# A change to a kernel

A Trainium2 kernel in raw Bass. Each change is traced through the code before it is run; then its result is given, and at the end why.

## The inputs

The reference program's inputs, by name, type and shape:

~~~text
x: float32 [12500, 32]
src: int32 [400000]
dst: int32 [400000]
edge_attr_10: float32 [400000, 10]
edge_attr_3: float32 [400000, 3]
edge_attr_32: float32 [400000, 32]
edge_weight: float32 [400000]
L1_gnn_u: float32 [1, 4]
L1_gnn_m1_g1: float32 [64]
L1_gnn_m1_b1: float32 [64]
L1_gnn_m1_w1: float32 [64, 64]
L1_gnn_m1_c1: float32 [64]
L1_gnn_m1_g2: float32 [64]
L1_gnn_m1_b2: float32 [64]
L1_gnn_m1_w2: float32 [64, 64]
L1_gnn_m1_c2: float32 [64]
L1_gnn_m1_g3: float32 [64]
L1_gnn_m1_b3: float32 [64]
L1_gnn_m1_w3: float32 [64, 64]
L1_gnn_m1_c3: float32 [64]
L1_gnn_m2_g1: float32 [96]
L1_gnn_m2_b1: float32 [96]
L1_gnn_m2_w1: float32 [96, 96]
L1_gnn_m2_c1: float32 [96]
L1_gnn_m2_g2: float32 [96]
L1_gnn_m2_b2: float32 [96]
L1_gnn_m2_w2: float32 [96, 96]
L1_gnn_m2_c2: float32 [96]
L1_gnn_m2_g3: float32 [96]
L1_gnn_m2_b3: float32 [96]
L1_gnn_m2_w3: float32 [96, 32]
L1_gnn_m2_c3: float32 [32]
L2_gnn_w: float32 [4, 32, 32]
L2_gnn_fc_w: float32 [1, 64]
L2_gnn_fc_b: float32 [1]
L2_gnn_bias: float32 [32]
L3_gnn_fc1_w1: float32 [10, 16]
L3_gnn_fc1_w2: float32 [16, 512]
L3_gnn_fc2_w1: float32 [10, 16]
L3_gnn_fc2_w2: float32 [16, 384]
~~~

## The kernel

This version passes the check below. Parts that the changes do not touch are left out, as marked.

~~~python
from contextlib import ExitStack
import numpy as np
import concourse.bass as bass
from concourse import mybir
P = 128
T = 5
SLOTS = 5
N, E, F = 12500, 400000, 32
NB = -(-N // P)
NP = NB * P
GROUPS = E // (P * T)
ITERS = GROUPS // SLOTS
# ... lines 13 to 21 left out
AX = mybir.AxisListType
EPS = 1e-5
SPAN = 16
STRIPS = 3
VT = 294
VR = VT * P
SCAN = VT // STRIPS
LONG = STRIPS * P
assert VR >= NP + E // SPAN and SCAN * STRIPS == VT and SCAN <= P
ONE, FULL = 1, 16
# ... lines 32 to 41 left out
def rep(ap, axis, n):
    a = ap.unsqueeze(axis)
    shape = list(a.shape)
    shape[axis] = n
    return a.broadcast_to(shape)
def cut(ap, **sizes):
    return ap.rearrange("p (t w) -> p t w", **sizes)
# ... lines 49 to 66 left out
HALF_WINDOWS = 2 * NB
HALF_P = P // 2
WIDE = F + 1
SPLIT = 100
QUARTERS, QE = 4, T * P // 4
def first_hot(nc, m, g, j):
    return nc.vector.tensor_tensor(cut(m["onehot"][j][:, :], t=T), rep(m["keys"][:, bass.ds(T * g, T)], 2, P),
                                   rep(m["ps"][RAMP_BANK][:, 0:P], 1, T), ALU.is_equal)
def further_hot(nc, m, g, k):
    return nc.vector.scalar_tensor_tensor(cut(m["onehot_more"][:, :], t=T), rep(m["keys"][:, bass.ds(T * g, T)], 2, P),
                                          m["starts"][:, bass.ds(k, 1)], rep(m["ps"][RAMP_BANK][:, 0:P], 1, T),
                                          ALU.subtract, ALU.is_equal)
# ... lines 79 to 81 left out
    first = nc.s_assert_within(word & 255, 0, HALF_WINDOWS - 1, skip_runtime_bounds_check_because="a half window's number")
    n = nc.s_assert_within((word >> 8) & 127, 1, NB, skip_runtime_bounds_check_because="a group has one visit or more")
    further = nc.s_assert_within(word >> 15, 0, GROUPS * NB, skip_runtime_bounds_check_because="at most NB visits each")
    return first, n, further
def sums_done(nc, dve, m, s, last="added"):
    _, n, further = half_window_of(nc, dve, m, s, GROUPS - 1)
    before = further + GROUPS - 1
    dve.wait_ge(s[last], ONE + before + n)
def split_visits_dve(nc, dve, m, s, g, acc, width):
    first, n, further = half_window_of(nc, dve, m, s, g)
    before = further + g
    def add(k, at):
        dve.wait_ge(s["summed"], ONE + before + k + 1)
        dve.wait_ge(s["gained"], ONE + before + k)
        nc.vector.tensor_reduce(m["joined"][:, :], m["ps"][7][:, 0:PIECES * width].rearrange("p (k w) -> p w k", k=PIECES), AX.X, ALU.add
                                ).then_inc(s["added"], 1)
        dve.wait_ge(s["added"], ONE + before + k + 1)
        block = acc[:, bass.ds(at * width, width)]
        nc.vector.tensor_tensor(block, block, m["joined"][:, :], ALU.add).then_inc(s["gained"], 1)
# ... lines 101 to 105 left out
    _, n, further = half_window_of(nc, pe, m, s, g)
    before = further + g
# ... lines 108 to 110 left out
            mm = nc.tensor.matmul(m["ps"][7][:, 0:width], hot[:, t * P:(t + 1) * P], rows[:, t, :],
                                  start=t == 0, stop=t == T - 1)
# ... lines 113 to 118 left out
    odd, to = m["acc"], m["acc_moved"]
# ... lines 120 to 139 left out
def key_row_of(m, g, rows="key_rows"):
# ... lines 141 to 171 left out
                link(nc.vector.tensor_copy(before, m["ps"][5][0:GC, c:c + 1]))
# ... lines 173 to 194 left out
                nc.tensor.transpose(m["ps"][c][0:GC, 0:P], m["least"][:, cols], m["ident"][:, :])
                mm = nc.tensor.transpose(m["ps"][c][0:GC, P:2 * P], m["most"][:, cols], m["ident"][:, :])
            mm.then_inc(s["turned"], 1)
            pe.wait_ge(s["counted"], ONE + 1)
            nc.tensor.matmul(m["ps"][5][0:GC, 0:SLOTS], m["before"][0:GC, 0:GC], m["wide"][0:GC, :], start=True, stop=True)
            nc.tensor.matmul(m["ps"][6][0:GC, 0:SLOTS], m["ones"][0:GC, 0:GC], m["wide"][0:GC, :],
                             start=True, stop=True).then_inc(s["prefixed"], 1)
# ... lines 202 to 217 left out
                mm = nc.tensor.transpose(m["ps"][k][0:width, (i % 4) * P:(i % 4 + 1) * P], m["keys"][:, i * P:i * P + width],
                                         m["ident"][:, :])
# ... lines 220 to 225 left out
        to = m["rows_turned"][:, 4 * P * k:4 * P * (k + 1)]
# ... lines 227 to 307 left out
            nc.vector.tensor_scalar(m["before"][:, :], m["ramp"][:, :], m["part"][:, :], None, ALU.is_gt)
# ... lines 309 to 333 left out
                nc.tensor.matmul(m["ps"][k][:, 0:T * F], m["zeros"][:, :], m["zero_row"][:, 0:T * F], start=True, stop=False,
                                 skip_group_check=True)
            nc.tensor.matmul(m["ps"][3][:, 0:T * NB], m["zeros"][:, :], m["zero_row"][:, 0:T * NB], start=True, stop=False,
                             skip_group_check=True)
# ... lines 338 to 340 left out
                    pe.sem_inc(s["going"], 1)
                    for t in range(T):
                        mm = nc.tensor.matmul(m["ps"][3][:, t * NB:(t + 1) * NB], m["hot_low"][j][:, t * P:(t + 1) * P],
                                              m["hot_high"][j][:, t * NB:(t + 1) * NB],
                                              start=False, stop=False, skip_group_check=True)
                    mm.then_inc(s["counted"][j], 1)
                    pe.wait_ge(s["squared"], ONE + SLOTS * i + j + 1)
                    nc.tensor.matmul(m["ps"][1][:, 0:T * F], m["ones"][:, :], m["attr"][j][:, :],
                                     start=False, stop=False, skip_group_check=True)
                    nc.tensor.matmul(m["ps"][2][:, 0:T * F], m["ones"][:, :], m["attr_square"][j][:, :],
                                     start=False, stop=False, skip_group_check=True).then_inc(s["attr_used"][j], 1)
            nc.tensor.matmul(m["ps"][3][:, 0:T * NB], m["zeros"][:, :], m["zero_row"][:, 0:T * NB], start=False, stop=True,
                             skip_group_check=True).then_inc(s["histogram"], 1)
# ... lines 354 to 359 left out
        self.nc, self.m, self.s, self.per, self.first = nc, m, s, RANKED[stage], RANKED_FROM[stage]
        self.look, self.ramp = m["ps"][look_bank][:, 0:T * NB], ramp
    def at(self, i, n):
        return self.per * i + n
# ... lines 364 to 389 left out
        pe.sem_inc(s["going"], 1)
        for t in range(T):
            mm = nc.tensor.matmul(m["ps"][2 + t // 4][:, t % 4 * P:(t % 4 + 1) * P], m["hot_low"][n][:, t * P:(t + 1) * P],
                                  m["ident_half"][:, :], start=True, stop=True)
# ... lines 394 to 408 left out
        pe.sem_inc(s["going"], 1)
# ... lines 410 to 415 left out
            mm = nc.tensor.matmul(m["ps"][COUNT_BANK][:, wide], m["hot_low"][n][:, tile], m["hot_high"][n][:, wide],
                                  start=False, stop=False, skip_group_check=True)
# ... lines 418 to 430 left out
def stage_convolve(nc, m, s):
    W = F + 1
# ... lines 433 to 437 left out
        pe.sem_inc(s["going"], 1)
        for q in range(QUARTERS):
            rows = slice(32 * q, 32 * q + EMB)
            mm = nc.tensor.matmul(m["ps"][0][32 * q:32 * q + 2 * K16, 0:QE], m["w_hidden"][rows, :], m["emb"][j][rows, :], start=True, stop=True)
# ... lines 442 to 472 left out
            link(nc.vector.tensor_copy(m["ps"][RAMP_BANK][:, 0:P], m["ramp"][:, :]))
# ... lines 474 to 517 left out
            nc.tensor.matmul(m["ps"][COUNT_BANK][:, 0:T * NB], m["ident"][:, :], m["base"][:, :], start=True, stop=False,
                             skip_group_check=True)
# ... lines 520 to 551 left out
                sp.sem_inc(s["going_sp"], 1)
# ... lines 553 to 578 left out
                    pool.sem_inc(s["going"], 1)
# ... lines 580 to 586 left out
CHUNK = 500
# ... lines 588 to 618 left out
            link(nc.vector.tensor_copy(total, m["ps"][1][:, 0:NB]))
# ... lines 620 to 777 left out
XA = F + HEADS
# ... lines 779 to 800 left out
def stage_edges_second(nc, m, s):
    W = H + 1
# ... lines 803 to 974 left out
def stage_nodes(nc, m, s):
    W = H + 1
# ... lines 977 to 1137 left out
def stage_attention_tables(nc, m, s):
    with nc.Block() as block:
# ... lines 1140 to 1201 left out
        def _(dve):
# ... lines 1203 to 1246 left out
            turned = m["ps"][4][:, 0:STRIPS * SCAN].rearrange("p (c q) -> p q c", q=SCAN)
# ... lines 1248 to 1254 left out
            rest = m["left"][:, :].rearrange("p (b c) -> p b c", c=XA)
            pieces = m["row_pieces"][:, :].rearrange("p (b k c) -> p b k c", k=PIECES, c=XA)
# ... lines 1257 to 1260 left out
def stage_attention_scatter(nc, m, s):
    OWN = PIECES * XA
    OF_BANK = ((0, 3), (3, T))
    banks = lambda j, k: m["ps"][2 * (j % 3) + k]
    owned = lambda j, t: banks(j, t // 3)[:, (t % 3) * OWN:(t % 3 + 1) * OWN]
    of_window = lambda w: m["row_pieces"][:, bass.ds(w * OWN, OWN)]
    def turned_further_dve(dve, i, j):
        _, n, further = half_window_of(nc, dve, m, s, SLOTS * i + j)
# ... lines 1269 to 1285 left out
    def own_pe(pe, i, j):
        g = SLOTS * i + j
        first, n, further = half_window_of(nc, pe, m, s, g)
# ... lines 1289 to 1358 left out
def stage_attention_weigh(nc, m, s):
# ... lines 1360 to 1366 left out
    def weigh(eng, j, first, last):
        v, first, last = first // SPAN, first % SPAN, (last - 1) % SPAN + 1
# ... lines 1369 to 1401 left out
    with nc.Block() as block:
# ... lines 1403 to 1411 left out
        def _(pool):
            def owns(i, j):
# ... lines 1414 to 1416 left out
                for v in range(VG):
                    nc.gpsimd.indirect_dma_start(
                        out=m["own"][j][:, v * HEADS:(v + 1) * HEADS], out_offset=None, in_=m["own_dram"],
                        in_offset=bass.IndirectOffsetOnAxis(ap=m["source_now"][j][:, v:v + 1], axis=0),
                    ).then_inc(s["own_in"][j], 16)
            def part(i, j):
# ... lines 1423 to 1553 left out
def stage_attention_unite(nc, m, s):
    W = HF + HEADS
# ... lines 1556 to 1571 left out
    def add_dve(dve, i, j):
        n = VSLOTS * i + j
        dve.wait_ge(s["summed"], ONE + n + 1)
        for v in range(VG):
# ... lines 1576 to 1578 left out
            blocks = m["acc"][:, bass.ds(b * W, 2 * W)]
# ... lines 1580 to 1592 left out
    with nc.Block() as block:
# ... lines 1594 to 1610 left out
        def _(dve):
# ... lines 1612 to 1623 left out
            acc = m["acc"][:, 0:NB * W].rearrange("p (b w) -> p b w", w=W)
# ... lines 1625 to 1676 left out
U8, K16 = 8, 16
# ... lines 1678 to 1681 left out
ST = 5 * U8
TP_BEHIND, TP_AHEAD = 3, 2
def turn_words_dve(nc, link, m):
    window, words, first, visits = m["window"][0:1, :], m["turn_words"][0:1, :], m["row_first"][0:1, :], m["row_visits"][0:1, :]
# ... lines 1686 to 1696 left out
def stage_directions(nc, m, s):
    with nc.Block() as block:
        @block.sync
        def _(sp):
# ... lines 1701 to 1704 left out
            for c in range(3):
                to = slice((c + 1) * P, (c + 2) * P)
# ... lines 1707 to 1710 left out
            for dotted in range(2):
                for u in range(U8):
                    rows = m["w_second"][K16 * u:K16 * (u + 1), 4 * U8 * dotted:4 * U8 * (dotted + 1)]
                    for k in range(2):
                        part = m["conv_w2"][:, (1 - k) * P:(2 - k) * P].rearrange("k (o e n) -> k o e n", e=2, n=U8)[:, :, dotted, u]
                        sp.dma_start(rows[:, k * U8:(k + 1) * U8], part, allow_slow_non_contiguous=True).then_inc(s["weights"], 16)
                    part = m["conv_w2"][:, 256 + 64 * dotted:320 + 64 * dotted].rearrange("k (o n) -> k o n", n=U8)[:, :, u]
# ... lines 1718 to 1726 left out
        def _(dve):
# ... lines 1728 to 1732 left out
            to = m["tmp"][:, :].rearrange("p (b f) -> p b f", f=F)
# ... lines 1734 to 1742 left out
            for k in range(PIECES):
                piece = m["x_pieces"][:, :].rearrange("p (b e k w) -> p b e k w", e=4, k=PIECES, w=U8)[:, :, :, k, :]
                piece, rest = (v.rearrange("p b e w -> p (b e) w") for v in (piece, left))
# ... lines 1746 to 1754 left out
            dve.wait_ge(s["weights"], 16 * (8 + 6 * U8))
# ... lines 1756 to 1773 left out
HALVES = ((0, 3 * P), (3 * P, 2 * P))
def stage_tensor_product(nc, m, s):
    W = F
    CHUNKS = 4
    blocks = lambda: m["u"][:, :].rearrange("p (t b w) -> p t b w", t=T, b=4)
    axes = lambda j: m["axes"][j][:, :].rearrange("p (t c) -> p t c", c=3)
    columns = lambda half: slice(HALVES[half][0], sum(HALVES[half]))
    bank_pair = lambda at, width: m["banks"][:, at * 512:(at + 2) * 512].rearrange("p (k e) -> p k e", k=2)[:, :, 0:width]
# ... lines 1782 to 1788 stand in the diff
        return [ROUNDS * r + 1 + k for k in range(ROUNDS)]
    def at(i, j, off):
        return i + (j + off) // SLOTS, (j + off) % SLOTS
    def there(i, j, off):
        return not isinstance(i, int) or 0 <= SLOTS * i + j + off < GROUPS
    def hot(g, k):
        return nc.vector.scalar_tensor_tensor(cut(m["onehot_more"][:, :], t=T), rep(m["keys"][:, bass.ds(T * g, T)], 2, P),
                                              m["starts"][:, bass.ds(k, 1)], rep(m["ramp"][:, :], 1, T), ALU.subtract, ALU.is_equal)
    def words_of(eng, g):
        eng.sem_inc(s["windows"], 1)
        word = eng.value_load(m["window"][32:33, bass.ds(g, 1)], min_val=0, max_val=2 ** 30)
        block = lambda v: nc.s_assert_within(v, 0, HALF_WINDOWS - 1, skip_runtime_bounds_check_because="a half window's number")
        visits = lambda v: nc.s_assert_within(v, 0, NB, skip_runtime_bounds_check_because="a group's visits")
        return block(word & 255), visits((word >> 15) & 127), block(word >> 22), visits((word >> 8) & 127)
    def turn_words(eng, i, j):
        g = SLOTS * i + j
        if isinstance(i, int) and not 0 <= g < GROUPS:
# ... lines 1806 to 1816 stand in the diff
        if again:
            sp.wait_ge(s["gated"], ONE + g - SLOTS + 1)
        sp.dma_start(m["key_row"][j % 3][:, :], key_row_of(m, g, "dst_rows")).then_inc(s["key_in"][j], 16)
        sp.dma_start(m["axes"][j][:, :], m["dirs_dram"][:, bass.ds(g * 3 * T, 3 * T)]).then_inc(s["axes_in"][j], 16)
        sp.dma_start(m["strength"][j][:, :], m["edge_weight"][:, bass.ds(g * T, T)]).then_inc(s["axes_in"][j], 16)
        if again:
            sp.wait_ge(s["doubled"], ONE + CHUNKS * (g - SLOTS + 1))
        for k, name in enumerate(("h1", "h2")):
# ... lines 1825 to 1845 stand in the diff
    def act_outputs(act, i, j, half):
        act.wait_ge(s["contracted"], ONE + 2 * (SLOTS * i + j) + half + 1)
        nc.scalar.copy(m["outputs"][:, columns(half)], m["ps"][1][:, 0:HALVES[half][1]]).then_inc(s["outputs_out"], 1)
# ... lines 1849 to 1851 left out
    def act_units(act, i, j, half):
        act.wait_ge(s["unit_sums"], ONE + 2 * (SLOTS * i + j) + half + 1)
        nc.scalar.copy(m["units"][half][:, :], m["ps"][1][:, 0:HALVES[half][1]]).then_inc(s["units_out"], 1)
    def act_turn(act, i, j):
# ... lines 1856 to 1862 left out
            act_outputs(act, *at(i, j, -1), 1)
        if there(i, j, -2):
# ... lines 1865 to 1890 stand in the diff
            dve.wait_ge(s["hidden_in"][j], 32 * (i + 1))
        for pair in range(2):
            dve.wait_ge(s["brackets"], ONE + CHUNKS * (SLOTS * i + j) + 2 * half + pair + 1)
            nc.vector.tensor_tensor(m["first"][2 * half + pair][:, :].rearrange("p (k e) -> p k e", k=2), bank_pair(4 + 2 * pair, width),
                                    rep(m["h1"][j][:, columns(half)], 1, 2), ALU.mult).then_inc(s["weighted"], 1)
# ... lines 1896 to 1902 left out
    def dve_totals(dve, i, j):
# ... lines 1904 to 1907 left out
        summed = cut(m["summed"][:, :], t=T)
        dve.wait_ge(s["returned"], ONE + g + 1)
        dve.wait_ge(s["prepared"], ONE + (min(g + 4, GROUPS) if isinstance(i, int) else g + 4))
        nc.vector.tensor_tensor(along, out[:, :, 1:4, 0:K16], rep(r, 3, K16), ALU.mult).then_inc(s["along"], 1)
        nc.vector.tensor_tensor(vectors, rep(out[:, :, 0, K16:K16 + U8], 2, 3), rep(r, 3, U8), ALU.mult).then_inc(s["vector_parts"], 1)
        dve.wait_ge(s["along"], ONE + g + 1)
        nc.vector.tensor_reduce(summed, along.rearrange("p t c w -> p t w c"), AX.X, ALU.add).then_inc(s["totalled"], 1)
        dve.wait_ge(s["vector_parts"], ONE + g + 1)
        nc.vector.tensor_tensor(vectors, vectors, out[:, :, 1:4, K16:K16 + U8], ALU.add).then_inc(s["vectored"], 1)
        dve.wait_ge(s["totalled"], ONE + g + 1)
        nc.vector.tensor_tensor(cut(m["unbounded"][:, :], t=T), summed, out[:, :, 0, 0:K16], ALU.add).then_inc(s["summed_up"], 1)
# ... lines 1919 to 1924 left out
    def dve_rows(dve, i, j):
# ... lines 1926 to 1929 left out
        nc.vector.tensor_tensor(rows[:, :, K16:ST].rearrange("p t (w c) -> p t c w", c=3),
                                m["vectors"][:, :].rearrange("p (t c w) -> p t c w", t=T, c=3),
                                rep(rows[:, :, 0:U8], 2, 3), ALU.mult).then_inc(s["edge_rows"], 1)
    def dve_turned_further(dve, i, j, n):
        def turned(k):
            return nc.vector.tensor_scalar(m["turned_more"][:, :], m["key_row"][j % 3][:, :], m["part_at"][:, k], None, ALU.is_equal)
        with dve.If(n > 1):
            _, visits, further = half_window_of(nc, dve, m, s, SLOTS * i + j)
            dve.wait_ge(s["key_in"][j], 16 * (i + 1))
            turned(slice(1, 2)).then_inc(s["more_turned"], 1)
            with dve.If(visits > 2), dve.Fori(2, visits) as k:
                dve.wait_ge(s["more_owned"], ONE + further + k - 1)
                turned(bass.ds(k, 1)).then_inc(s["more_turned"], 1)
            dve.wait_ge(s["more_owned"], ONE + further + visits - 1)
            dve.sem_inc(s["going_dve"], 1)
# ... lines 1945 to 1970 stand in the diff
        if there(i, j, 0):
            dve_first(dve, i, j, 0)
# ... lines 1973 to 1981 stand in the diff
            dve_first(dve, i, j, 1)
        if there(i, j, -3):
# ... lines 1984 to 1986 left out
            dve_rows(dve, *at(i, j, -2))
        if there(i, j, 0):
# ... lines 1989 to 1994 stand in the diff
        for chunk in range(CHUNKS):
            if chunk % 2 == 0 and not (isinstance(i, int) and g == 0):
# ... lines 1997 to 2000 left out
            if chunk % 2:
                mm.then_inc(s["brackets"], 1)
    def pe_units(pe, i, j, half):
# ... lines 2004 to 2007 left out
        for chunk in range(CHUNKS):
            if chunk % 2 == 0:
                pe.wait_ge(s["weighted"], ONE + CHUNKS * g + 2 * half + chunk // 2 + 1)
# ... lines 2011 to 2014 left out
    def pe_spread(pe, i, j, half):
        g = SLOTS * i + j
        pe.wait_ge(s["units_out"], ONE + 2 * g + half + 1)
        for chunk in range(CHUNKS):
            if chunk % 2 == 0 and not (isinstance(i, int) and g == GROUPS - 1 and half == 1):
                pe.wait_ge(s["weighted"], ONE + CHUNKS * g + 2 * half + chunk // 2 + 3)
# ... lines 2021 to 2040 left out
    def pe_turn_inputs(pe, i, j, half):
        g = SLOTS * i + j
        pe.wait_ge(s["prepared"], ONE + g + 1)
        pe.wait_ge(s["flipped"], ONE + 2 * g + half)
        first, width = HALVES[half]
        for t in range(width // P):
            mm = nc.tensor.transpose(m["ps"][0][:, t * P:(t + 1) * P], m["u"][:, first + t * P:first + (t + 1) * P], m["ident"][:, :])
        mm.then_inc(s["turned"], 1)
    def pe_return(pe, i, j):
        g = SLOTS * i + j
        pe.wait_ge(s["outputs_out"], ONE + 2 * g + 2)
        pe.wait_ge(s["summed_up"], ONE + g)
        for t in range(T):
            mm = nc.tensor.transpose(m["ps"][2 + t // 4][:, t % 4 * P:(t % 4 + 1) * P], m["outputs"][:, t * P:(t + 1) * P], m["ident"][:, :])
# ... lines 2055 to 2069 stand in the diff
            pe.wait_ge(s["first_added"], ONE + SLOTS * i + j + 1)
            if not (isinstance(i, int) and SLOTS * i + j == GROUPS - 1):
                pe.wait_ge(s["summed_up"], ONE + SLOTS * i + j + 2)
# ... lines 2073 to 2079 stand in the diff
        of_block = lambda b: m["x_pieces"][:, bass.ds(b * OWN, OWN)]
        pe.wait_ge(s["turned_in"][j], 16 * (i + 1))
        if not (isinstance(i, int) and g == 0):
            pe.wait_ge(s["flipped"], ONE + 2 * g)
        pe.sem_inc(s["going"], 1)
        for t in range(T):
            mm = nc.tensor.matmul(owned(t), m["hot_turned"][j % 3][:, t * P:(t + 1) * P], of_block(first), start=t == 0, stop=True,
                                  skip_group_check=True)
        mm.then_inc(s["owned"], 1)
    def pe_own_further(pe, i, j, n):
        g = SLOTS * i + j
        of_block = lambda b: m["x_pieces"][:, bass.ds(b * OWN, OWN)]
        with pe.If(n > 1):
            begin, visits, further = half_window_of(nc, pe, m, s, g)
            with pe.Fori(1, visits) as k:
                b = nc.s_assert_within(begin + k, 0, HALF_WINDOWS - 1, skip_runtime_bounds_check_because="visits end in the last window")
                pe.wait_ge(s["more_turned"], ONE + further + k)
                pe.sem_inc(s["going"], 1)
# ... lines 2098 to 2100 left out
                mm.then_inc(s["more_owned"], 1)
# ... lines 2102 to 2130 left out
        if there(i, j, 2):
            pe_own_further(pe, *at(i, j, 2), n_ahead)
    with nc.Block() as block:
# ... lines 2134 to 2143 stand in the diff
            sp.wait_ge(s["finished"], ONE + 1)
            sp.dma_start(m["out"], m["x"][:, :]).then_inc(s["stored"], 16)
# ... lines 2146 to 2161 stand in the diff
            act_turn(act, -1, SLOTS - 1)
            for j in range(SLOTS):
                act_turn(act, 0, j)
# ... lines 2165 to 2173 left out
        @block.vector
        def _(dve):
            nc.vector.memset(m["acc"][:, :], 0.0).then_inc(s["added_up"], 1)
# ... lines 2177 to 2182 stand in the diff
            with dve.Fori(0, (ITERS - 2) // ROUNDS) as r:
                for i in rounds_of(r):
                    for j in range(SLOTS):
                        dve_turn(dve, i, j)
            for j in range(SLOTS):
                dve_turn(dve, ITERS - 1, j)
# ... lines 2189 to 2196 stand in the diff
            link(nc.vector.tensor_tensor(m["x"][:, :], m["x"][:, :], m["acc"][:, 0:NB * W], ALU.add))
            dve.wait_ge(s["halves_in"], 32)
            link(nc.vector.tensor_tensor(m["x"][:, :], m["x"][:, :], m["tmp"][:, :], ALU.add))
            layer_norm(nc, dve, link, s, 1, cubed(m["x"]), cubed(m["tmp"]), m["mean"][:, :], m["root"][:, :])
            nc.vector.nop().then_inc(s["finished"], 1)
        @block.tensor
        def _(pe):
            first, n, _ = half_window_of(nc, pe, m, s, 0)
# ... lines 2205 to 2217 left out
def build(nc, d):
    with ExitStack() as ctx:
# ... lines 2220 to 2232 left out
        def sb(name, cols, dt=F32, parts=P, into=None):
            t = (into or ctx).enter_context(nc.sbuf_tensor(f"{name}_{nc.next_id()}", [parts, cols], dt))
            m[name] = t
            return t
        def hot_tiles(scope, dt, n=SLOTS):
            sb("keys", COLS, into=scope); sb("onehot_more", T * P, dt, into=scope)
            m["onehot"] = [scope.enter_context(nc.sbuf_tensor(f"onehot_{nc.next_id()}", [P, T * P], dt)) for k in range(n)]
# ... lines 2240 to 2261 left out
        m["banks"] = ctx.enter_context(nc.psum_tensor("banks", [P, 8 * 512], F32))
# ... lines 2263 to 2275 left out
        with ExitStack() as scope:
# ... lines 2277 to 2298 left out
            with ExitStack() as turns:
# ... lines 2300 to 2310 left out
                with ExitStack() as inner:
                    m["rows"] = [inner.enter_context(nc.sbuf_tensor(f"rows{j}", [P, T * SPLIT], BF16)) for j in range(SLOTS)]
                    m["index"] = [inner.enter_context(nc.sbuf_tensor(f"index{j}", [P, T], I32)) for j in range(SLOTS)]
# ... lines 2314 to 2322 left out
            with ExitStack() as inner:
# ... lines 2324 to 2328 left out
                m["flipped"] = [inner.enter_context(nc.sbuf_tensor(f"flipped{k}", [C2, T * P], F32)) for k in range(2)]
# ... lines 2330 to 2364 left out
        with ExitStack() as scope:
# ... lines 2366 to 2375 left out
            with ExitStack() as inner:
# ... lines 2377 to 2381 left out
                stage_attention_scatter(nc, m, sems("att_scatter", "going going_sp going_dve going_pool windows owned joined more_owned more_turned",
                                                    "turned_in key_in place_now scattered"))
        with ExitStack() as inner:
# ... lines 2385 to 2387 left out
            stage_attention_weigh(nc, m, sems("att_weigh", "going_pool most sums owned bent topped shifted exped weighed pool_weighed totalled summed",
                                              "row_in own_in source_now rows_free vec_out"))
        with ExitStack() as inner:
# ... lines 2391 to 2395 left out
            stage_attention_tops(nc, m, sems("att_tops", "step turned edged edges_turned rowed edges_back fallen turned_back made"))
        with ExitStack() as inner:
            W = HF + HEADS
            sb("acc", (NB + 1) * W, into=inner); sb("total", NB * HEADS, into=inner); sb("slab", SLAB * P, into=inner)
            sb("slab_turned", SLAB * P, into=inner); sb("sb_w_in", F, into=inner); sb("sb_bias", F, into=inner); sb("ramp_two", 2 * P, into=inner)
            for name, cols in (("vec", VG * HF), ("rows", VG * W), ("hot", VG * 2 * P)):
                m[name] = [inner.enter_context(nc.sbuf_tensor(f"{name}_{nc.next_id()}", [P, cols], F32)) for j in range(VSLOTS)]
            stage_attention_unite(nc, m, sems("att_unite", "to_root rooted weights step going going_sp slab turned flipped result result_out windows numbered scaled summed added",
# ... lines 2404 to 2410 stand in the diff
            sb("x_pieces", HALF_WINDOWS * PIECES * F, BF16, into=scope); sb("part_at", NB, into=scope)
            with ExitStack() as inner:
                sb("dirs", COLS * 3, into=inner)
                sb("squared", max(COLS * 3, HALF_WINDOWS * F), into=inner); sb("length", COLS, into=inner)
                sb("unit_int", P + 1, I32, into=inner); sb("unit", P + 1, into=inner)
                stage_directions(nc, m, sems("dirs", "halves_in aimed loaded weights stored step cleared permuted to_root rooted"))
            with ExitStack() as inner:
                for name, cols, dt in (("index", T, I32), ("axes", T * 3, F32), ("strength", T, F32), ("h1", T * P, F32), ("h2", T * P, F32), ("rows_x", T * F, F32),
                                       ("rows", T * ST, F32)):
                    m[name] = [inner.enter_context(nc.sbuf_tensor(f"{name}_{nc.next_id()}", [P, cols], dt)) for _ in range(SLOTS)]
                m["hot_half"] = [inner.enter_context(nc.sbuf_tensor(f"hot_half{j}", [P, T * P], BF16)) for j in range(SLOTS)]
                m["u_turned"] = [inner.enter_context(nc.sbuf_tensor(f"u_turned{k}", [P, T * P], F32)) for k in range(3)]
                m["first"] = [inner.enter_context(nc.sbuf_tensor(f"first{q}", [P, 2 * HALVES[q // 2][1]], F32)) for q in range(4)]
                m["second"] = [inner.enter_context(nc.sbuf_tensor(f"second{p}", [P, 2 * T * P], F32)) for p in range(2)]
                m["units"] = [inner.enter_context(nc.sbuf_tensor(f"units{h}", [P, HALVES[h][1]], F32)) for h in range(2)]
                for name, cols in (("u", T * P), ("outputs", T * P), ("dots", T * 48), ("summed", T * K16),
# ... lines 2427 to 2435 stand in the diff
    a = np.asarray(a)
    return np.ascontiguousarray(a.reshape(GROUPS, P, T, -1).transpose(1, 0, 2, 3).reshape(P, -1))
def laid_out(x, src, dst, edge_attr_10, edge_attr_3, edge_attr_32, edge_weight, **w):
# ... lines 2439 to 2445 left out
    out = dict(
        x_in=np.ascontiguousarray(x_in.reshape(NB, P, F).transpose(1, 0, 2).reshape(P, -1)),
        src=by_group(src), dst=by_group(dst), pairs=by_group(np.stack([src, dst], 1)),
# ... lines 2449 to 2493 left out
~~~

## The check

Each version is built for the chip and then run in the instruction-level simulator with its race detector on. The run must end, and the outputs must be finite and agree with the reference within bounds. A version can fail by a data race, a semaphore race, a deadlock, NaN or inf, wrong values, a read of memory that it has not written, or a refusal by the build. The simulator fills memory that was never written with NaN and refuses most reads of bytes that still belong to an earlier tile.

## Change 1, to the kernel above

~~~diff
--- before.py
+++ after.py
@@ -1782,7 +1782,10 @@
     returned = lambda: m["banks"][:, 2 * 512:2 * 512 + T * P].rearrange("p (t c w) -> p t c w", t=T, c=CHUNKS)
     OWN = PIECES * F
     owned = lambda t: m["ps"][0][:, t * OWN:(t + 1) * OWN]
-    sums_at = lambda k: m["ps"][3][:, P + k * W:P + (k + 1) * W]
+    WP = PIECES * W
+    sums_at = lambda k: m["ps"][3][:, P + k * WP:P + (k + 1) * WP]
+    pieces = lambda j: m["pieces"][j][:, :].rearrange("p (t e) -> p t e", t=T)
+    piece = lambda j, k: pieces(j)[:, :, k * W:(k + 1) * W]
     ROUNDS = 3
     assert (ITERS - 2) % ROUNDS == 0
     def rounds_of(r):
@@ -1806,11 +1809,13 @@
             first, n, _ = half_window_of(nc, eng, m, s, g + 2 if g < 0 else g - 3)
             return first, n, first, n
         return words_of(eng, g)
+    def sp_index(sp, i, j):
+        sp.wait_ge(s["copied"][j], ONE + i)
+        sp.dma_start(m["index"][j][:, :], m["src"][:, bass.ds((SLOTS * i + j) * T, T)]).then_inc(s["indexed"][j], 16)
     def sp_group(sp, i, j, again):
         g = SLOTS * i + j
-        if again:
-            sp.wait_ge(s["copied"][j], ONE + i)
-        sp.dma_start(m["index"][j][:, :], m["src"][:, bass.ds(g * T, T)]).then_inc(s["indexed"][j], 16)
+        if there(i, j, 2) and (again or j >= SLOTS - 2):
+            sp_index(sp, *at(i, j, 2))
         if again or j >= 3:
             sp.wait_ge(s["owned"], ONE + g - 1)
         sp.dma_start(m["hot_turned"][j % 3][:, :], m["turned_dram"][bass.ds(g, 1)].rearrange("g p e -> (g p) e")).then_inc(s["turned_in"][j], 16)
@@ -1825,21 +1830,56 @@
             sp.dma_start(m[name][j][:, :],
                          m["hidden_dram"][bass.ds(g, 1), K16 * k:K16 * (k + 1), :].rearrange("g h e -> (g h) e").unsqueeze(0).broadcast_to([U8, K16, T * P])
                          ).then_inc(s["hidden_in"][j], 16)
+        if there(i, j, -1):
+            sp_hot(sp, *at(i, j, -1), again)
+    def sp_hot(sp, i, j, again):
+        g = SLOTS * i + j
         if again:
-            sp.wait_ge(s["hot_whole"], ONE + g - SLOTS + 1)
+            sp.wait_ge(s["first_summed"], ONE + g - SLOTS + 1)
             sp.sem_inc(s["going_sp"], 1)
         sp.dma_start(m["hot_half"][j][:, :], m["hot_dram"][bass.ds(g, 1)].rearrange("g p e -> (g p) e")).then_inc(s["hot_in"][j], 16)
+    def pool_gather(pool, i, j):
+        pool.wait_ge(s["indexed"][j], 16 * (i + 1))
+        pool.wait_ge(s["copied"][j], ONE + i)
+        pool.sem_inc(s["going_pool"], 1)
+        for t in range(T):
+            nc.gpsimd.indirect_dma_start(
+                out=m["rows_x"][j][:, t * F:(t + 1) * F], out_offset=None, in_=m["x_table"],
+                in_offset=bass.IndirectOffsetOnAxis(ap=m["index"][j][:, t:t + 1], axis=0),
+            ).then_inc(s["gathered"][j], 16)
+    def pool_pieces(pool, i, j):
+        g = SLOTS * i + j
+        pool.wait_ge(s["piece"], ONE + g + 1)
+        rest = cut(m["rest"][:, :], t=T)
+        nc.gpsimd.tensor_tensor(rest, cut(m["rows"][j][:, :], t=T)[:, :, U8:ST], piece(j, 0), ALU.subtract).then_inc(s["rest"], 1)
+        pool.wait_ge(s["second_piece"], ONE + g + 1)
+        nc.gpsimd.tensor_tensor(piece(j, 2), rest, piece(j, 1), ALU.subtract).then_inc(s["split"], 1)
+    def pool_prepare(pool, i, j):
+        g = SLOTS * i + j
+        u, r = blocks(), axes(j)
+        part = m["dots"][:, :].rearrange("p (t c w) -> p t c w", t=T, c=3)
+        pool.wait_ge(s["copied"][j], ONE + i + 1)
+        pool.wait_ge(s["axes_in"][j], 32 * (i + 1))
+        pool.wait_ge(s["joined"], ONE + g + 1)
+        nc.gpsimd.tensor_tensor(part, u[:, :, 0:3, K16:2 * K16], rep(r, 3, K16), ALU.mult).then_inc(s["multiplied"], 1)
+        nc.gpsimd.tensor_tensor(u[:, :, 0:3, 0:K16], rep(u[:, :, 3, K16:2 * K16], 2, 3), rep(r, 3, K16), ALU.mult).then_inc(s["multiplied"], 1)
+    def pool_turn(pool, i, j):
+        if there(i, j, 3):
+            pool_gather(pool, *at(i, j, 3))
+        if there(i, j, -4):
+            pool_pieces(pool, *at(i, j, -4))
+        pool_prepare(pool, i, j)
     def act_inputs(act, i, j):
         act.wait_ge(s["gathered"][j], 16 * T * (i + 1))
         act.wait_ge(s["turned"], ONE + 2 * (SLOTS * i + j))
         rows = m["rows_x"][j][:, :].rearrange("p (t b w) -> p t b w", t=T, b=4)
         nc.scalar.copy(blocks()[:, :, :, K16:K16 + U8], rows).then_inc(s["copied"][j], 1)
-    def act_hot(act, i, j):
-        g = SLOTS * i + j
-        act.wait_ge(s["hot_in"][j], 16 * (i + 1))
-        if not (isinstance(i, int) and g < 2):
-            act.wait_ge(s["first_summed"], ONE + g - 1)
-        nc.scalar.copy(m["onehot"][j % 3][:, :], m["hot_half"][j][:, :]).then_inc(s["hot_whole"], 1)
+    def act_first_piece(act, i, j):
+        act.wait_ge(s["edge_rows"], ONE + SLOTS * i + j + 1)
+        nc.scalar.copy(piece(j, 0), cut(m["rows"][j][:, :], t=T)[:, :, U8:ST]).then_inc(s["piece"], 1)
+    def act_second_piece(act, i, j):
+        act.wait_ge(s["rest"], ONE + SLOTS * i + j + 1)
+        nc.scalar.copy(piece(j, 1), cut(m["rest"][:, :], t=T)).then_inc(s["second_piece"], 1)
     def act_flip(act, i, j, half):
         act.wait_ge(s["turned"], ONE + 2 * (SLOTS * i + j) + half + 1)
         nc.scalar.copy(m["u_turned"][j % 3][:, columns(half)], m["ps"][0][:, 0:HALVES[half][1]]).then_inc(s["flipped"], 1)
@@ -1865,26 +1905,24 @@
             act_tanh(act, *at(i, j, -2))
         if there(i, j, 1):
             act_flip(act, *at(i, j, 1), 1)
+        if there(i, j, -2):
+            act_first_piece(act, *at(i, j, -2))
         if there(i, j, 0):
             act_units(act, i, j, 1)
-        if there(i, j, -1):
-            act_hot(act, *at(i, j, -1))
+        if there(i, j, -2):
+            act_second_piece(act, *at(i, j, -2))
         if there(i, j, 2):
             act_inputs(act, *at(i, j, 2))
-    def dve_front(dve, i, j):
-        g = SLOTS * i + j
-        u, r = blocks(), axes(j)
-        part = m["dots"][:, :].rearrange("p (t c w) -> p t c w", t=T, c=3)
-        dve.wait_ge(s["copied"][j], ONE + i + 1)
+    def dve_join(dve, i, j):
+        g = SLOTS * i + j
         dve.wait_ge(s["owned"], ONE + g + 1)
+        dve.wait_ge(s["turned"], ONE + 2 * g)
         nc.vector.tensor_reduce(m["u"][:, :].rearrange("p (b w) -> p b w", w=F)[:, :, K16 + U8:F],
                                 m["ps"][0][:, 0:T * OWN].rearrange("p (b k w) -> p b w k", k=PIECES, w=U8), AX.X, ALU.add).then_inc(s["joined"], 1)
-        dve.wait_ge(s["joined"], ONE + g + 1)
-        dve.wait_ge(s["axes_in"][j], 32 * (i + 1))
-        nc.vector.tensor_tensor(part, u[:, :, 0:3, K16:2 * K16], rep(r, 3, K16), ALU.mult).then_inc(s["multiplied"], 1)
-        nc.vector.tensor_tensor(u[:, :, 0:3, 0:K16], rep(u[:, :, 3, K16:2 * K16], 2, 3), rep(r, 3, K16), ALU.mult)
-        dve.wait_ge(s["multiplied"], ONE + g + 1)
-        nc.vector.tensor_reduce(u[:, :, 3, 0:K16], part.rearrange("p t c w -> p t w c"), AX.X, ALU.add).then_inc(s["prepared"], 1)
+    def dve_front(dve, i, j):
+        g = SLOTS * i + j
+        dve.wait_ge(s["multiplied"], ONE + 2 * (g + 1))
+        nc.vector.tensor_reduce(blocks()[:, :, 3, 0:K16], m["dots"][:, :].rearrange("p (t c w) -> p t w c", t=T, c=3), AX.X, ALU.add).then_inc(s["prepared"], 1)
     def dve_first(dve, i, j, half):
         width = HALVES[half][1]
         if half == 0:
@@ -1945,26 +1983,36 @@
     def dve_add(sums, to):
         block = m["acc"][:, bass.ds(to * W, W)]
         return nc.vector.tensor_tensor(block, block, sums, ALU.add)
-    def dve_first_visit(dve, i, j, first, n):
+    def dve_join_sums(k):
+        return nc.vector.tensor_reduce(m["joined"][:, k * W:(k + 1) * W], sums_at(k).rearrange("p (k w) -> p w k", k=PIECES), AX.X, ALU.add)
+    def dve_first_visit(dve, i, j, n):
         g = SLOTS * i + j
         if not (isinstance(i, int) and g == GROUPS - 1):
             dve.wait_ge(s["returned"], ONE + g + 2)
         dve.wait_ge(s["first_summed"], ONE + g + 1)
-        dve_add(sums_at(0), first).then_inc(s["first_added"], 1)
+        dve_join_sums(0).then_inc(s["first_added"], 1)
         with dve.If(n > 1):
             hot(g, 1).then_inc(s["more_hot"], 1)
+    def dve_first_gain(dve, i, j, first):
+        g = SLOTS * i + j
+        dve.wait_ge(s["first_added"], ONE + g + 1)
+        dve_add(m["joined"][:, 0:W], first).then_inc(s["first_gained"], 1)
     def dve_further_visits(dve, i, j, n):
         g = SLOTS * i + j
-        add = dve_add
         with dve.If(n > 1):
             begin, visits, further = half_window_of(nc, dve, m, s, g)
             block_of_visit = lambda k: nc.s_assert_within(begin + k, 0, HALF_WINDOWS - 1, skip_runtime_bounds_check_because="visits end in the last window")
             with dve.If(visits > 2), dve.Fori(2, visits) as k:
                 dve.wait_ge(s["summed"], ONE + further + k - 1)
-                add(sums_at(1), block_of_visit(k - 1)).then_inc(s["added"], 1)
+                dve_join_sums(1).then_inc(s["added"], 1)
+                dve.wait_ge(s["added"], ONE + further + k - 1)
+                dve_add(m["joined"][:, W:2 * W], block_of_visit(k - 1)).then_inc(s["gained"], 1)
                 hot(g, k).then_inc(s["more_hot"], 1)
+                dve.wait_ge(s["gained"], ONE + further + k - 1)
             dve.wait_ge(s["summed"], ONE + further + visits - 1)
-            add(sums_at(1), block_of_visit(visits - 1)).then_inc(s["added"], 1)
+            dve_join_sums(1).then_inc(s["added"], 1)
+            dve.wait_ge(s["added"], ONE + further + visits - 1)
+            dve_add(m["joined"][:, W:2 * W], block_of_visit(visits - 1)).then_inc(s["gained"], 1)
     def dve_turn(dve, i, j):
         if there(i, j, -3) or there(i, j, 2):
             first, n, _, n_ahead = turn_words(dve, i, j)
@@ -1973,9 +2021,11 @@
         if there(i, j, 1):
             dve_front(dve, *at(i, j, 1))
         if there(i, j, -3):
-            dve_first_visit(dve, *at(i, j, -3), first, n)
+            dve_first_visit(dve, *at(i, j, -3), n)
         if there(i, j, -1):
             dve_second(dve, *at(i, j, -1), 1)
+        if there(i, j, -3):
+            dve_first_gain(dve, *at(i, j, -3), first)
         if there(i, j, -2):
             dve_totals(dve, *at(i, j, -2))
         if there(i, j, 0):
@@ -1989,6 +2039,7 @@
             dve_second(dve, i, j, 0)
         if there(i, j, 2):
             dve_turned_further(dve, *at(i, j, 2), n_ahead)
+            dve_join(dve, *at(i, j, 2))
     def pe_brackets(pe, i, j, half):
         g = SLOTS * i + j
         pe.wait_ge(s["flipped"], ONE + 2 * g + half + 1)
@@ -2055,15 +2106,15 @@
         mm.then_inc(s["returned"], 1)
     def pe_product(to, rows, hot):
         for t in range(T):
-            mm = nc.tensor.matmul(to, hot[:, t * P:(t + 1) * P], rows[:, t, U8:ST], start=t == 0, stop=t == T - 1)
+            mm = nc.tensor.matmul(to, hot[:, t * P:(t + 1) * P], rows[:, t, :], start=t == 0, stop=t == T - 1)
         return mm
     def pe_first_visit(pe, i, j):
         g = SLOTS * i + j
-        pe.wait_ge(s["edge_rows"], ONE + g + 1)
-        pe.wait_ge(s["hot_whole"], ONE + g + 1)
+        pe.wait_ge(s["split"], ONE + g + 1)
+        pe.wait_ge(s["hot_in"][j], 16 * (i + 1))
         pe.wait_ge(s["first_added"], ONE + g)
         pe.wait_ge(s["summed_up"], ONE + g + 1)
-        pe_product(sums_at(0), cut(m["rows"][j][:, :], t=T), m["onehot"][j % 3]).then_inc(s["first_summed"], 1)
+        pe_product(sums_at(0), pieces(j), m["hot_half"][j]).then_inc(s["first_summed"], 1)
     def pe_further_visits(pe, i, j, n):
         with pe.If(n > 1):
             _, visits, further = half_window_of(nc, pe, m, s, SLOTS * i + j)
@@ -2073,7 +2124,7 @@
             pe.sem_inc(s["going"], 1)
             with pe.Fori(1, visits) as k:
                 pe.wait_ge(s["more_hot"], ONE + further + k)
-                pe_product(sums_at(1), cut(m["rows"][j][:, :], t=T), m["onehot_more"]).then_inc(s["summed"], 1)
+                pe_product(sums_at(1), pieces(j), m["onehot_more"]).then_inc(s["summed"], 1)
                 pe.wait_ge(s["added"], ONE + further + k)
     def pe_own(pe, i, j, first):
         g = SLOTS * i + j
@@ -2134,10 +2185,15 @@
         @block.sync
         def _(sp):
             for j in range(SLOTS):
+                sp_index(sp, 0, j)
+            for j in range(SLOTS):
                 sp_group(sp, 0, j, False)
-            with sp.Fori(1, ITERS) as i:
+            with sp.Fori(1, ITERS - 1) as i:
                 for j in range(SLOTS):
                     sp_group(sp, i, j, True)
+            for j in range(SLOTS):
+                sp_group(sp, ITERS - 1, j, True)
+            sp_hot(sp, ITERS - 1, SLOTS - 1, True)
             sp.wait_ge(s["all_added"], ONE + 1)
             sp.dma_start(m["tmp"][HALF_P:P, :], m["acc"][0:HALF_P, NB * W:HALF_WINDOWS * W]).then_inc(s["halves_in"], 16)
             sp.dma_start(m["tmp"][0:HALF_P, W:NB * W], m["acc"][HALF_P:P, NB * W:(HALF_WINDOWS - 1) * W]).then_inc(s["halves_in"], 16)
@@ -2146,16 +2202,17 @@
             sp.wait_ge(s["stored"], 16)
         @block.gpsimd
         def _(pool):
-            with pool.Fori(0, ITERS) as i:
+            for j in range(3):
+                pool_gather(pool, 0, j)
+            for j in range(SLOTS):
+                pool_turn(pool, 0, j)
+            with pool.Fori(1, ITERS - 1) as i:
                 for j in range(SLOTS):
-                    pool.wait_ge(s["indexed"][j], 16 * (i + 1))
-                    pool.wait_ge(s["copied"][j], ONE + i)
-                    pool.sem_inc(s["going_pool"], 1)
-                    for t in range(T):
-                        nc.gpsimd.indirect_dma_start(
-                            out=m["rows_x"][j][:, t * F:(t + 1) * F], out_offset=None, in_=m["x_table"],
-                            in_offset=bass.IndirectOffsetOnAxis(ap=m["index"][j][:, t:t + 1], axis=0),
-                        ).then_inc(s["gathered"][j], 16)
+                    pool_turn(pool, i, j)
+            for j in range(SLOTS):
+                pool_turn(pool, ITERS - 1, j)
+            for j in range(4):
+                pool_pieces(pool, *at(ITERS, j, -4))
         @block.scalar
         def _(act):
             act_inputs(act, 0, 0)
@@ -2177,6 +2234,7 @@
             dve.wait_ge(s["added_up"], ONE + 1)
             _, n, _ = half_window_of(nc, dve, m, s, 0)
             dve_turned_further(dve, 0, 0, n)
+            dve_join(dve, 0, 0)
             dve_turn(dve, -1, SLOTS - 1)
             for j in range(SLOTS):
                 dve_turn(dve, 0, j)
@@ -2189,8 +2247,8 @@
             for j in range(3):
                 dve_turn(dve, ITERS, j)
             _, n, further = half_window_of(nc, dve, m, s, GROUPS - 1)
-            dve.wait_ge(s["first_added"], ONE + GROUPS)
-            dve.wait_ge(s["added"], ONE + further + n - 1)
+            dve.wait_ge(s["first_gained"], ONE + GROUPS)
+            dve.wait_ge(s["gained"], ONE + further + n - 1)
             link = Chain(dve, s["step"])
             cubed = lambda t: t[:, :].rearrange("p (b f) -> p b f", f=F)
             nc.vector.memset(m["tmp"][0:HALF_P, 0:W], 0.0).then_inc(s["all_added"], 1)
@@ -2404,7 +2462,7 @@
                                               "vec_in"))
         attention.close()
         with ExitStack() as scope:
-            hot_tiles(scope, F32, 3); sb("turned_more", T * P, BF16, into=scope)
+            hot_tiles(scope, BF16, 0); sb("turned_more", T * P, BF16, into=scope)
             m["hot_turned"] = [scope.enter_context(nc.sbuf_tensor(f"hot_turned_{nc.next_id()}", [P, T * P], BF16)) for k in range(3)]
             m["key_row"] = [scope.enter_context(nc.sbuf_tensor(f"key_row_{nc.next_id()}", [P, T * P], F32)) for k in range(3)]
             sb("w_tensor", 512, into=scope); sb("w_second", 8 * U8, into=scope); sb("unit_sum", F, into=scope); sb("unit_spread", P, into=scope)
@@ -2427,9 +2485,10 @@
                                    ("unbounded", T * K16), ("bounded", T * K16), ("vectors", T * 24)):
                     sb(name, cols, into=inner)
                 m["along"] = m["dots"]
-                sb("acc", HALF_WINDOWS * F, into=inner)
+                sb("acc", HALF_WINDOWS * F, into=inner); sb("joined", 2 * F, into=inner); sb("rest", T * F, into=inner)
+                m["pieces"] = [inner.enter_context(nc.sbuf_tensor(f"pieces{j}", [P, T * PIECES * F], BF16)) for j in range(SLOTS)]
                 stage_tensor_product(nc, m, sems(
-                    "tp", "hot_whole halves_in all_added going_sp going_dve joined owned more_owned more_turned step to_root rooted finished stored added_up going going_pool multiplied prepared turned flipped brackets weighted "
+                    "tp", "piece rest second_piece split first_gained gained halves_in all_added going_sp going_dve joined owned more_owned more_turned step to_root rooted finished stored added_up going going_pool multiplied prepared turned flipped brackets weighted "
                     "unit_sums units_out spread doubled contracted outputs_out returned along vector_parts totalled vectored summed_up bounded gated edge_rows "
                     "windows first_summed first_added more_hot summed added", "gathered indexed axes_in hidden_in copied key_in hot_in turned_in"))
 def by_group(a):
~~~

### Trace

1. The diff, hunk by hunk.
 - `sums_at` widens to `PIECES * W` columns of bank 3; `pieces(j)` and `piece(j, k)` view new bf16 buffers.
 - SP: `sp_index` leads by two groups; `sp_hot` trails by one and waits `first_summed`.
 - Pool: `pool_gather`, `pool_pieces`, `pool_prepare` (`rest`, `pieces`, `dots`, `u`; `multiplied`, `rest`, `split`).
 - ACT: `act_hot` goes; `act_first_piece`, `act_second_piece` come.
 - DVE: `dve_join` (bank 0, `u`) separates from `dve_front`; sums go through `joined`, then `acc` (`first_gained`, `gained`).
 - PE: `pe_product` reads 96-column bf16 rows, `hot_half[j]` for the first visit.
 - SP and Pool loops are peeled; the DVE prologue gains a join and the epilogue waits on gains.
 - Allocations: `hot_tiles(scope, BF16, 0)`, `joined`, `rest`, five `pieces`, new semaphores.

2. Space and bank extent. The owned layout needs T*PIECES*32 columns in one bank; with PIECES = 3 that is 480. `sums_at(0)` is 128..223 and `sums_at(1)` 224..319, inside 512. Removed bytes: three onehots 7680, `onehot_more` 1280. Added: `pieces` 5*5*96*2 = 4800, `rest` 640, `joined` 256. The total shrinks. The stage's semaphore names come to 49 singles plus 8*5 = 89, below the 256 on the core, of which some are reserved.

3. Operand legality. Pool's `tensor_tensor` instructions read and write only `u`, `axes`, `dots`, `rows`, `rest`, `pieces`, all SBUF. The Trainium skill's PSUM page bars GpSimd from PSUM; none is touched. The PE product has bf16 on both sides and fp32 output. bf16 outputs come from copies and subtracts, not accumulation. The views match those DVE used. `m["onehot"]` is empty now, and no printed line of these two stages uses it; parts of `stage_directions` are left out.

4. `dots` is also `along`. Can Pool write it while DVE uses it? DVE turn t runs first(t,0), front(t+1), first_visit(t-3), second(t-1,1), first_gain(t-3), totals(t-2), first(t,1), further(t-3), rows(t-2), second(t,0), then `dve_join` for t+2. Pool's write for t+2 waits `s["joined"], ONE + g + 1`, hence after totals(t-2). `dve_totals` waits `prepared` at (t-2)+4 = t+2, so front(t+1) has already consumed `dots`. Both directions close.

5. `u` is a single buffer. For g, ACT writes columns 16:24 after `turned >= ONE + 2g`; join writes 24:32 after the same value; Pool writes 0:16 of blocks 0..2 after both; `dve_front` writes block 3 after `multiplied >= ONE + 2(g+1)`. PE transposes after `prepared`. Pool's two increments come from one engine, and `pool_prepare(g+1)` cannot start before join(g+1), which follows front(g). The count has one meaning. `pool_prepare`'s second write misses everything its first instruction reads.

6. Bank 0. `pe_own(g)` waits `flipped >= ONE + 2g`, then join reads. With n > 1, `dve_turned_further` waits the last `more_owned` before the join. PE's next writer, `pe_turn_inputs(g)`, waits `prepared`, which follows the join. No same-bank overlap.

7. Join position: can DVE block at the end of turn t? It needs owned(t+2) and both transposes of t+1. For n > 1 the passing code already waited there for `more_owned` of t+2, which follows `pe_own(t+2)`, itself after `flipped` 2(t+2). PE reaches this without DVE turn t+1. At the prologue join(0) needs `turned` ONE; turn -1 runs front(0), then join(1) needs two transposes of group 0, released by prepared(0). Closed.

8. Piece chain and deadlock. ACT turn t waits edge_rows(t-2) before `act_units(t,1)`. DVE reaches rows(t-2) after further_visits(t-3). Could PE need units_out(t,1) before serving those visits? `pe_spread(t,1)` also waits `weighted` at 4t+5, which is `dve_first(t+1,0)`, a turn later, so it stands after the visits. A contraction of t needs `doubled` from second(t,0), also after rows. PE's turn order is left out, but either step before the visits would already stall the old code on DVE's wait.

9. Pool ahead of DVE. front(t+1) needs Pool turn t+1: gather(t+4), pieces(t-3), prepare(t+1). Pieces(t-3) need ACT turn t-1 and DVE rows in turn t-1. ACT's second piece waits `rest`, produced with only prepare up to t behind it, so there is no cycle. gather(t+4) needs its index, issued at the head of sp_group(t+2); sp_group(t+1) before it waits owned(t-1), gated(t-4), doubled(t-4), and sp_hot(t) waits first_summed(t-5). All are older turns.

10. Start-up by numbers. SP loads indices 0..4, then groups 0..2. Group 3 issues index 5 after copied(0), then waits owned count 2, reached in turn -1. Pool turn 2 needs index 5; turn 3 needs index 6 from group 4's head; turn 4 needs index 7 and piece(0). Each is available. At the end, ITERS = 125: Pool's gather stops at group 624 in turn 621, turns cover pieces 0..620, and four extra calls cover 621..624. SP's final `sp_hot` loads slot 4 of iteration 124. Counts meet.

11. Reuse of slots. `hot_half[j]` is rewritten after first_summed(g-5), its only reader now. `index[j]` waits the previous `copied`, past the gather. `axes[j]` waits gated(g-5), which follows totals and, through `multiplied`, Pool's read. `rows[j]` is read by ACT and Pool; split to first_summed to first_visit(g-1) precedes rows(g) in DVE order. `pieces[j]` rewriting follows edge_rows(g), after DVE consumed all visits of g-5. `rest` for g+1 is written after edge_rows(g+1), which follows first_summed(g), past split(g).

12. `joined` and `acc`. first_gain(g) waits `first_added >= ONE + g + 1`, so its read is ordered. `first_gained` is not awaited per group: can first_gain(g+1) read stale `acc`? It waits first_added for g+1, attached to a DVE instruction issued after the previous gain; the Trainium skill's PSUM page calls the VectorE queue strict FIFO, and the passing code also let a later increment (`prepared`) cover an earlier DVE write to `u`. In further visits every join is awaited through `added`; each loop gain is awaited through `gained`. The last gain is covered by the next first_added or the epilogue's `gained` wait.

13. Bank 3. first_visit(g) on PE waits first_added(g-1) and summed_up(g). DVE's join waits returned(g+1) and first_summed(g). PE's further visits wait first_added(g) and summed_up for g+1, then `added` each time, now raised when the PSUM read ends. The next return waits summed_up(g+1), after join(g) in DVE order. No PE write meets a read, and no open group is cleared.

14. Values: piece 0, piece 1 and the remainder are each formed after a wait; PE waits `split`, which also covers ACT's writes. One-hots are exact in bf16, and three pieces carry nearly all of fp32.

15. Nothing found fails. The riskiest new access is Pool's write of `dots`, shared with `along`; `pool.wait_ge(s["joined"], ONE + g + 1)` closes it with join last in the turn. The remaining doubt is the omitted PE turn order and the `stage_directions` lines. The forecast is a pass.

Verdict before the run: it passes the check (chance of passing: 82 in 100).

### Result

The version passed the check. It also gave the right result on a Trainium2 chip.

## Why change 1 passed

A near version deadlocked:

~~~text
DeadlockException: Deadlock detected!
simulate(): machine quiescent with 16 timeline(s) still parked — deadlock:
  core 0 I-12196: parked on SemWait { wait: SyncWait { sync_type: semaphore, id: 155, ant_name: Some("tp_indexed1"), wait_mode: sem_ge_imm, wait_value: Some(32), wait_reg: None }, receive_overhead_ns: 8 }
  core 0 I-12560: parked on SemWait { wait: SyncWait { sync_type: semaphore, id: 124, ant_name: Some("tp_turned"), wait_mode: sem_ge_imm, wait_value: Some(8), wait_reg: None }, receive_overhead_ns: 8 }
[cut]
~~~

From that version to this one:

~~~diff
--- before.py
+++ after.py
@@ -1810,9 +1810,11 @@
             return first, n, first, n
         return words_of(eng, g)
+    def sp_index(sp, i, j):
+        sp.wait_ge(s["copied"][j], ONE + i)
+        sp.dma_start(m["index"][j][:, :], m["src"][:, bass.ds((SLOTS * i + j) * T, T)]).then_inc(s["indexed"][j], 16)
     def sp_group(sp, i, j, again):
         g = SLOTS * i + j
-        if again:
-            sp.wait_ge(s["copied"][j], ONE + i)
-        sp.dma_start(m["index"][j][:, :], m["src"][:, bass.ds(g * T, T)]).then_inc(s["indexed"][j], 16)
+        if there(i, j, 2) and (again or j >= SLOTS - 2):
+            sp_index(sp, *at(i, j, 2))
         if again or j >= 3:
             sp.wait_ge(s["owned"], ONE + g - 1)
@@ -2184,8 +2186,12 @@
         def _(sp):
             for j in range(SLOTS):
+                sp_index(sp, 0, j)
+            for j in range(SLOTS):
                 sp_group(sp, 0, j, False)
-            with sp.Fori(1, ITERS) as i:
+            with sp.Fori(1, ITERS - 1) as i:
                 for j in range(SLOTS):
                     sp_group(sp, i, j, True)
+            for j in range(SLOTS):
+                sp_group(sp, ITERS - 1, j, True)
             sp_hot(sp, ITERS - 1, SLOTS - 1, True)
             sp.wait_ge(s["all_added"], ONE + 1)
~~~

The tightest place is Pool's in-order program: in `pool_turn`, `pool_gather` for group t+3 stands ahead of `pool_prepare` for group t. The index for t+3 must therefore arrive without needing `prepared` of t.

In the near version, `sp_group` loads its own group's index. The message shows `tp_indexed1` waiting for 32, which is the gather of group 6, in Pool turn 3. Index 6 stands behind group 5's loads on SP, and those wait for `gated` of group 0. That needs `dve_totals` of group 0, which waits `prepared` at `ONE + (g + 4)`, so group 3 must be prepared. Pool's `pool_prepare` for group 3 sits behind the parked gather, so the cycle closes. The second line, `tp_turned` at 8 = 1 + 2*3 + 1, fits the flip of group 3's first half: PE cannot transpose before `prepared` of group 3. The owners of the two instructions are likely Pool and ACT; the message does not name them.

Here `sp_index(sp, *at(i, j, 2))` stands first in `sp_group`, so index 6 leaves at group 4's head and index 7 at group 5's head, before the `gated` wait. The rule comes from the code's waits and program order; the message confirms the cycle.

The trace in hindsight. The forecast was right. Step 9 decided it: the index for gather(t+4) stands at the head of `sp_group(t+2)`, behind owned(t-1), gated(t-4), doubled(t-4), first_summed(t-5) and the `copied` waits of `sp_index`, at the latest copied(t-1). Step 10 gives the start-up case, with "index 6 from group 4's head". Recounted, both hold; gated(t-4) needs prepared(t-1), from Pool turn t-1, two turns before the gather. Step 8 rested on PE's left-out turn order, and step 3 left the unseen `stage_directions` lines open; the pass settles both doubts for this run. Step 15 called the shared `dots` and `along` the riskiest access; the near run shows that the index lead was at least as tight.

To carry over. When an in-order engine gets a prefetch ahead of work it newly takes over, follow the prefetch's input back through the issuing queue's earlier waits, and check that none needs that later work, using real group numbers at start-up.
